# A change to a kernel

A Trainium2 kernel in Tile for eight cores. Each change is traced through the code before it is run; then its result is given, and at the end why.

## The inputs

From the reference program:

~~~python
kernel_name = 'mk_decoder_preln_d1_seqx_r8_fc74ea'
~~~

The reference program's inputs, by name, type and shape, before any split over the cores:

~~~text
x: bfloat16 [128, 64, 128]
ctx_1024: bfloat16 [128, 64, 128]
L0_attn_Wqkv: bfloat16 [128, 3072]
L0_attn_Wo: bfloat16 [1024, 128]
L0_attn_bo: bfloat16 [128]
L0_xattn_Wq: bfloat16 [128, 128]
L0_xattn_Wk: bfloat16 [128, 128]
L0_xattn_Wv: bfloat16 [128, 128]
L0_xattn_Wo: bfloat16 [128, 128]
L0_ffn_gate_w: bfloat16 [16, 128]
L0_ffn_gate_b: bfloat16 [16]
L0_ffn_We1: bfloat16 [16, 128, 64]
L0_ffn_be1: bfloat16 [16, 64]
L0_ffn_We2: bfloat16 [16, 64, 128]
L0_ffn_be2: bfloat16 [16, 128]
L0_ffn_We3: bfloat16 [16, 128, 64]
L0_ffn_be3: bfloat16 [16, 64]
L0_ffn_ws1: bfloat16 [128, 128]
L0_ffn_bs1: bfloat16 [128]
L0_ffn_ws2: bfloat16 [128, 128]
L0_ffn_bs2: bfloat16 [128]
L0_ffn_ws3: bfloat16 [128, 128]
L0_ffn_bs3: bfloat16 [128]
~~~

## The kernel

This version passes the check below.

~~~python
import math
import ml_dtypes
import numpy as np
from concourse import bass, mybir
from concourse.kernels.custom_comms.operand import get_peer_info
from concourse.libnrt import ArmIdentity
F32 = mybir.dt.float32
BF16 = mybir.dt.bfloat16
ACT = mybir.ActivationFunctionType
ALU = mybir.AluOpType
AX = mybir.AxisListType
NCORES = 8
NH = 2
HB = 8
HT = 512
NJ = 4
NEG = -1.0e9
def input_shard_spec():
    ax = ("core_a", "core_b", "hbm")
    return {"x": (ax, None, None), "ctx_1024": (ax, None, None)}
def _consts():
    bf = ml_dtypes.bfloat16
    p = np.arange(128)
    ident = np.eye(128, dtype=np.float32)
    pool = np.zeros((128, 16), np.float32)
    pool[p, (p // 64) * 8 + (p % 64) // 8] = 1.0 / 64.0
    hm = np.zeros((128, 4), np.float32)
    hm[p, (p // 8) % 4] = 1.0
    ca = np.concatenate([ident, pool, hm], axis=1).astype(bf)
    lm = np.zeros((128, 8, 2, 64), np.float32)
    for k in range(64):
        lm[k, :, :, k] = 1.0
    for h in range(16):
        lm[64 + h, h // 2, h % 2, :] = 1.0
    cm = np.zeros((128, 8, 64), np.float32)
    q = np.arange(64)
    cm[:64] = np.where(q[:, None] > q[None, :], NEG, 0.0)[:, None, :]
    cb = np.concatenate([lm.reshape(128, 1024), cm.reshape(128, 512)], axis=1).astype(bf)
    ce = np.zeros((16, 8, 2, 64), np.float32)
    for e in range(16):
        ce[e, e // 2, e % 2, :] = 1.0
    return ca, cb, ce.reshape(16, 1024).astype(bf)
def kernel(tc, ins, outs):
    nc = tc.nc
    ins = {k: v[tuple(slice(None) for _ in v.shape)] for k, v in ins.items()}
    out = outs[0][:, :, :].flatten().rearrange("(r h j p d) -> r h p j d", r=NCORES, h=NH, j=NJ, p=128)
    ca_np, cb_np, ce_np = _consts()
    ca_d = nc.inline_tensor(ca_np, name="cst_a")
    cb_d = nc.inline_tensor(cb_np, name="cst_b")
    ce_d = nc.inline_tensor(ce_np, name="cst_e")
    from contextlib import ExitStack
    with ExitStack() as es:
        cp = es.enter_context(tc.tile_pool(name="const", bufs=1))
        wp = es.enter_context(tc.tile_pool(name="work", bufs=2))
        pw = es.enter_context(tc.tile_pool(name="pwarm", bufs=1, space=bass.MemoryType.PSUM))
        pp = es.enter_context(tc.tile_pool(name="psum", bufs=7, space=bass.MemoryType.PSUM))
        def ps(dtype=F32):
            return pp.tile([128, 512 if dtype == F32 else 1024], dtype, tag="ps", name="ps")
        def ct(shape, dtype, name):
            return cp.tile(shape, dtype, name=name)
        def wt(shape, dtype, name):
            return wp.tile(shape, dtype, name=name)
        xr = ins["x"].flatten().rearrange("(h j p d) -> h p j d", h=NH, j=NJ, p=128)
        cr = ins["ctx_1024"].flatten().rearrange("(h j p d) -> h p j d", h=NH, j=NJ, p=128)
        xin = [ct([128, NJ, 128], BF16, f"xin{h}") for h in range(NH)]
        cin = [ct([128, NJ, 128], BF16, f"cin{h}") for h in range(NH)]
        ca = ct([128, 148], BF16, "ca")
        cb = ct([128, 1536], BF16, "cb")
        ce = ct([128, 1024], BF16, "ce")
        wqkv = ct([128, 3072], BF16, "wqkv")
        wo = ct([128, 8, 128], BF16, "wo")
        xw = ct([128, 4, 128], BF16, "xw")
        we1 = ct([128, 16, 64], BF16, "we1")
        we3 = ct([128, 16, 64], BF16, "we3")
        we2 = ct([128, 8, 128], BF16, "we2")
        ws1 = ct([128, 128], BF16, "ws1")
        ws3 = ct([128, 128], BF16, "ws3")
        ws2 = ct([128, 128], BF16, "ws2")
        gw = ct([16, 128], BF16, "gw")
        gb = ct([128, 16], BF16, "gb")
        bo = ct([1, 128], BF16, "bo")
        b13 = ct([18, 128], BF16, "b13")
        b2a = ct([128, 128], BF16, "b2a")
        nc.sync.dma_start(xin[0][:], xr[0])
        nc.scalar.preload_act_table_set("natural_log_exp_and_others")
        nc.scalar.dma_start(ca[:], ca_d[:, :])
        nc.sync.dma_start(wqkv[:, 0:1024], ins["L0_attn_Wqkv"][:, 0:1024])
        nc.scalar.dma_start(wqkv[:, 1024:2048], ins["L0_attn_Wqkv"][:, 1024:2048])
        nc.sync.dma_start(xin[1][:], xr[1])
        nc.sync.dma_start(wqkv[:, 2048:3072], ins["L0_attn_Wqkv"][:, 2048:3072])
        nc.sync.dma_start(wo[:], ins["L0_attn_Wo"].rearrange("(h p) d -> p h d", p=128))
        nc.gpsimd.dma_start(bo[:], ins["L0_attn_bo"].rearrange("(o d) -> o d", o=1))
        nc.gpsimd.dma_start(xw[:, 1, :], ins["L0_xattn_Wk"][:, :])
        nc.gpsimd.dma_start(xw[:, 2, :], ins["L0_xattn_Wv"][:, :])
        nc.gpsimd.dma_start(xw[:, 0, :], ins["L0_xattn_Wq"][:, :])
        nc.gpsimd.dma_start(xw[:, 3, :], ins["L0_xattn_Wo"][:, :])
        nc.sync.dma_start(cin[0][:], cr[0])
        nc.sync.dma_start(cin[1][:], cr[1])
        nc.sync.dma_start(cb[:], cb_d[:, :])
        nc.sync.dma_start(we1[:], ins["L0_ffn_We1"].rearrange("e d i -> d e i"))
        nc.sync.dma_start(we3[:], ins["L0_ffn_We3"].rearrange("e d i -> d e i"))
        nc.sync.dma_start(we2[:], ins["L0_ffn_We2"].rearrange("(a b) i d -> (b i) a d", b=2))
        nc.sync.dma_start(ws1[:], ins["L0_ffn_ws1"][:, :])
        nc.sync.dma_start(ws3[:], ins["L0_ffn_ws3"][:, :])
        nc.sync.dma_start(ws2[:], ins["L0_ffn_ws2"][:, :])
        nc.sync.dma_start(gw[:], ins["L0_ffn_gate_w"][:, :])
        nc.sync.dma_start(gb[:], ins["L0_ffn_gate_b"].rearrange("(o d) -> o d", o=1).broadcast_to([128, 16]))
        nc.vector.memset(b2a[:], 0.0)
        nc.gpsimd.memset(ce[:].bitcast(F32), 0.0)
        nc.sync.dma_start(ce[0:16, :], ce_d[:, :])
        nc.sync.dma_start(b13[0:8, :], ins["L0_ffn_be1"].rearrange("(a b) i -> a (b i)", b=2))
        nc.sync.dma_start(b13[8:16, :], ins["L0_ffn_be3"].rearrange("(a b) i -> a (b i)", b=2))
        nc.sync.dma_start(b13[16:17, :], ins["L0_ffn_bs1"].rearrange("(o d) -> o d", o=1))
        nc.sync.dma_start(b13[17:18, :], ins["L0_ffn_bs3"].rearrange("(o d) -> o d", o=1))
        nc.sync.dma_start(b2a[0:16, :], ins["L0_ffn_be2"][:, :])
        nc.sync.dma_start(b2a[16:17, :], ins["L0_ffn_bs2"].rearrange("(o d) -> o d", o=1))
        ident = ca[:, 0:128]
        poolm = ca[:, 128:144]
        ones = ct([1, 128], BF16, "ones")
        nc.vector.memset(ones[:], 1.0)
        mhalf = ct([128, NJ], F32, "mhalf")
        nc.vector.memset(mhalf[:], -0.5)
        vaug = [ct([128, HB, 8, 18], BF16, f"vaug{h}") for h in range(NH)]
        vapad = [ct([128, 8, HB, 32], BF16, f"vapad{h}") for h in range(NH)]
        cta = [ct([128, HT], BF16, f"cta{h}") for h in range(NH)]
        for h in range(NH):
            nc.gpsimd.memset(vapad[h][:].bitcast(F32), 0.0)
            nc.gpsimd.memset(vaug[h][:].bitcast(F32), 0.0)
            nc.gpsimd.memset(vaug[h][0:64, :, :, 8:9], 1.0)
            nc.gpsimd.memset(vaug[h][64:128, :, :, 17:18], 1.0)
            nc.gpsimd.memset(cta[h][:].bitcast(F32), 0.0)
            nc.gpsimd.memset(cta[h][0:17, :], 1.0)
        wqT = ct([128, 8, 128], BF16, "wqT")
        wkT = ct([128, 8, 128], BF16, "wkT")
        xwT = ct([128, 4, 128], BF16, "xwT")
        gwT = ct([128, 16], BF16, "gwT")
        b13T = ct([128, 18], F32, "b13T")
        def wprep_x():
            t = ps(BF16)
            for k in range(4):
                nc.tensor.transpose(t[:, k * 128:(k + 1) * 128], xw[:, k, :], ident)
            nc.scalar.copy(xwT[:], t[:, 0:512].rearrange("p (a b) -> p a b", a=4))
        def wprep_a():
            for dst, off in ((wqT, 0), (wkT, 1024)):
                t = ps(BF16)
                for k in range(8):
                    nc.tensor.transpose(t[:, k * 128:(k + 1) * 128], wqkv[:, off + k * 128: off + (k + 1) * 128], ident)
                nc.scalar.copy(dst[:], t[:].rearrange("p (a b) -> p a b", a=8))
        def wprep_f():
            t = ps(BF16)
            nc.tensor.transpose(t[:, 0:16], gw[:], ident[0:16, 0:16])
            nc.tensor.transpose(t[:, 32:50], b13[:], ident[0:18, 0:18])
            nc.vector.tensor_copy(gwT[:], t[:, 0:16])
            nc.vector.tensor_copy(b13T[:], t[:, 32:50])
        def layernorm(src, name, on_pool=False):
            st = wt([128, NJ, 6], F32, "st")
            mv = wt([128, NJ, 2], F32, "mv")
            for j in range(NJ):
                nc.vector.bn_stats(st[:, j, :], src[:, j, :])
            for j in range(NJ):
                nc.vector.bn_aggr(mv[:, j, :], st[:, j, :])
            rs = wt([128, NJ], F32, "rs")
            ve = wt([128, NJ], F32, "ve")
            nc.vector.tensor_scalar(ve[:], mv[:, :, 1], 1e-5, None, op0=ALU.add)
            if on_pool:
                nc.gpsimd.tensor_tensor(rs[:], ve[:], mhalf[:], op=ALU.pow)
            else:
                lv = wt([128, NJ], F32, "lv")
                nc.scalar.activation(lv[:], ve[:], ACT.Ln)
                nc.scalar.activation(rs[:], lv[:], ACT.Exp, scale=-0.5)
            xn = wt([128, NJ, 128], BF16, name)
            for j in range(NJ):
                nc.vector.tensor_scalar(xn[:, j, :], src[:, j, :], mv[:, j, 0:1], rs[:, j:j + 1],
                                        op0=ALU.subtract, op1=ALU.mult)
            return xn
        def transpose4(xn, name, engine):
            t = ps(BF16)
            for j in range(NJ):
                nc.tensor.transpose(t[:, j * 128:(j + 1) * 128], xn[:, j, :], ident)
            o = wt([128, HT], BF16, name)
            if engine == "act":
                nc.scalar.copy(o[:], t[:, 0:512])
            else:
                nc.vector.tensor_copy(o[:], t[:, 0:512])
            return o
        S = [dict() for _ in range(NH)]
        wbank = pw.tile([128, 512], F32, name="wbank")
        zero = ct([128, 512], BF16, "zero")
        nc.vector.memset(zero[:].bitcast(F32), 0.0)
        def warm(src=None, n=1):
            src = zero[:] if src is None else src
            if len(src.shape) > 2:
                names = "abcde"[:len(src.shape) - 1]
                src = src.rearrange("p " + " ".join(names) + " -> p (" + " ".join(names) + ")")
            for _ in range(n):
                nc.tensor.matmul(wbank[:], lhsT=zero[:, 0:128], rhs=src, start=True, stop=True)
        def ctx_prep(h):
            cT = transpose4(cin[h], "ctxT", "act")
            kt = ps()
            nc.tensor.matmul(kt[:], lhsT=xwT[:, 1, :], rhs=cT[:], start=True, stop=True)
            ks = wt([128, HT], BF16, "ks")
            nc.scalar.copy(ks[:], kt[:])
            km = wt([128, HB, 4, 64], BF16, "km")
            for m in range(4):
                nc.gpsimd.tensor_scalar(km[:, :, m, :], ks[:].rearrange("p (b t) -> p b t", b=HB),
                                        ca[:, 144 + m:145 + m], None, op0=ALU.mult)
            for half in range(2):
                vp = ps()
                for bb in range(4):
                    b = half * 4 + bb
                    for h2 in range(2):
                        nc.tensor.matmul(vp[h2 * 64:(h2 + 1) * 64, bb * 128:(bb + 1) * 128],
                                         lhsT=cT[:, b * 64:(b + 1) * 64], rhs=xwT[:, 2, :], start=True, stop=True)
                for h2 in range(2):
                    src = vp[h2 * 64:(h2 + 1) * 64, :].rearrange("p (b c t d) -> p (b c) t d", b=4, c=8, t=2)[:, :, h2, :]
                    dst = vaug[h][h2 * 64:(h2 + 1) * 64, half * 4:half * 4 + 4, :, h2 * 9:h2 * 9 + 8].rearrange(
                        "p b c d -> p (b c) d")
                    nc.scalar.copy(dst, src)
            S[h]["km"] = km
        def attn(h):
            xn = layernorm(xin[h], "xn")
            yield
            xT = transpose4(xn, "xnT", "act")
            pt = ps()
            for j in range(NJ):
                nc.tensor.matmul(pt[:, j * 16:(j + 1) * 16], lhsT=xn[:, j, :], rhs=poolm, start=True, stop=True)
            P = wt([128, 64], BF16, "P")
            nc.vector.tensor_copy(P[:], pt[:, 0:64])
            warm(xT[:])
            yield
            ap_ = ps()
            for k in range(8):
                nc.tensor.matmul(ap_[:, k * 64:(k + 1) * 64], lhsT=wqkv[:, k * 128:(k + 1) * 128], rhs=P[:],
                                 start=True, stop=True)
            ag = wt([128, 8, 64], BF16, "ag")
            nc.scalar.copy(ag[:], ap_[:].rearrange("p (a b) -> p a b", a=8))
            warm(xT[:])
            yield
            par = []
            for wi, (w, nm) in enumerate(((wkT, "pa"), (wqT, "ra"))):
                dst = wt([128, HB, 8, 2, 8], BF16, nm)
                banks = [ps(), ps()]
                for k in range(8):
                    for h2 in range(2):
                        nc.tensor.matmul(banks[h2][:, k * 64:(k + 1) * 64], lhsT=w[h2 * 64:(h2 + 1) * 64, k, :],
                                         rhs=ag[h2 * 64:(h2 + 1) * 64, k, :], start=True, stop=True)
                for h2 in range(2):
                    src = banks[h2][:].rearrange("p (k b i) -> p b k i", k=8, b=HB)
                    if h2 == 0 or wi == 0:
                        nc.scalar.copy(dst[:, :, :, h2, :], src)
                    else:
                        nc.vector.tensor_copy(dst[:, :, :, h2, :], src)
                par.append(dst)
            pa, ra = par
            warm(ag[:])
            yield
            s1 = ps()
            for b in range(HB):
                nc.tensor.matmul(s1[:, b * 64:(b + 1) * 64], lhsT=pa[:, b].rearrange("p k t i -> p (k t i)"),
                                 rhs=xT[:, b * 64:(b + 1) * 64], start=True, stop=True)
            s2 = ps()
            for b in range(HB):
                j, b2 = b // 2, b % 2
                nc.tensor.matmul(s2[b2 * 64:(b2 + 1) * 64, j * 128:(j + 1) * 128], lhsT=xT[:, b * 64:(b + 1) * 64],
                                 rhs=ra[:, b].rearrange("p k t i -> p (k t i)"), start=True, stop=True)
            yield
            def softmax(s, n, m, nm):
                mx = wt([128, n], F32, nm + "m")
                v = s[:].rearrange("p (n m) -> p n m", n=n)
                nc.vector.tensor_reduce(mx[:], v, axis=AX.X, op=ALU.max)
                d = wt([128, n, m], F32, nm + "d")
                nc.vector.tensor_tensor(d[:], v, mx[:].unsqueeze(2).broadcast_to([128, n, m]), op=ALU.subtract)
                e = wt([128, n, m], BF16, nm + "e")
                nc.scalar.activation(e[:], d[:], ACT.Exp)
                sm = wt([128, n], F32, nm + "s")
                nc.vector.tensor_reduce(sm[:], e[:], axis=AX.X, op=ALU.add)
                rc = wt([128, n], F32, nm + "r")
                nc.vector.reciprocal(rc[:], sm[:])
                return e, rc
            e1, r1 = softmax(s1, 8, 64, "a")
            e2, r2 = softmax(s2, 64, 8, "b")
            warm(ra[:, 0:4], 2)
            warm(e1[:], 2)
            p2 = wt([128, 64, 8], BF16, "p2")
            nc.vector.tensor_tensor(p2[:], e2[:], r2[:].unsqueeze(2).broadcast_to([128, 64, 8]), op=ALU.mult)
            yield
            def tr(src, nm):
                t = ps(BF16)
                for j in range(NJ):
                    nc.tensor.transpose(t[:, j * 128:(j + 1) * 128], src[:, j * 128:(j + 1) * 128], ident)
                o = wt([128, NJ, 128], BF16, nm)
                nc.scalar.copy(o[:], t[:, 0:512].rearrange("p (a b) -> p a b", a=NJ))
                return o
            p1T = tr(e1[:].rearrange("p n m -> p (n m)"), "p1T")
            p2T = tr(p2[:].rearrange("p n m -> p (n m)"), "p2T")
            yield
            warm(e2[:], 2)
            ub = [ps(), ps()]
            for j in range(NJ):
                for b2 in range(2):
                    r = slice(b2 * 64, (b2 + 1) * 64)
                    nc.tensor.matmul(ub[b2][:, j * 128:(j + 1) * 128], lhsT=xn[r, j, :], rhs=p1T[r, j, :],
                                     start=True, stop=True)
            uT = wt([128, 16, NJ, 2, 8], BF16, "uT")
            for b2 in range(2):
                src = ub[b2][:].rearrange("p (j h i) -> p h j i", j=NJ, h=16)
                nc.scalar.copy(uT[:, :, :, b2, :], src)
            yield
            warm(p1T[:], 1)
            va = ps()
            for hh in range(16):
                k, h2 = hh // 2, hh % 2
                nc.tensor.matmul(va[h2 * 64:(h2 + 1) * 64, k * 64:(k + 1) * 64],
                                 lhsT=wqkv[:, 2048 + hh * 64:2048 + (hh + 1) * 64],
                                 rhs=uT[:, hh].rearrange("p j t i -> p (j t i)"), start=True, stop=True)
            for h2 in range(2):
                r = slice(h2 * 64, (h2 + 1) * 64)
                for u in range(2):
                    src = va[r, :].rearrange("p (g u b i) -> p g u b i", g=4, u=2, b=HB)[:, :, u]
                    dst = vapad[h][r].rearrange("p (g u) b c -> p g u b c", u=2)[:, :, u, :, u * 16 + h2 * 8:u * 16 + h2 * 8 + 8]
                    nc.scalar.copy(dst, src)
            yield
            warm(uT[:, 0:8], 1)
            ys = wt([128, HB, 128], BF16, "ys")
            for half in range(2):
                y = ps()
                for bb in range(4):
                    b = half * 4 + bb
                    for u in range(2):
                        for g in range(4):
                            nc.tensor.matmul(y[g * 32:(g + 1) * 32, bb * 128:(bb + 1) * 128],
                                             lhsT=vapad[h][:, 2 * g + u, b, :], rhs=wo[:, 2 * g + u, :],
                                             start=(u == 0), stop=(u == 1), tile_position=(0, 32 * g))
                nc.vector.tensor_tensor(ys[:, half * 4:half * 4 + 4, :], y[:].rearrange("p (b d) -> p b d", b=4),
                                        r1[:, half * 4:half * 4 + 4].unsqueeze(2).broadcast_to([128, 4, 128]), op=ALU.mult)
            yield
            warm(p2T[:], 1)
            ao = ps()
            nc.tensor.matmul(ao[:], lhsT=ones[:], rhs=bo[:].unsqueeze(1).broadcast_to([1, 4, 128]), start=True, stop=False,
                             skip_group_check=True)
            for b in range(HB):
                j, b2 = b // 2, b % 2
                nc.tensor.matmul(ao[b2 * 64:(b2 + 1) * 64, j * 128:(j + 1) * 128],
                                 lhsT=p2T[:, j, b2 * 64:(b2 + 1) * 64], rhs=ys[:, b, :], start=False, stop=True,
                                 skip_group_check=True)
            x1 = wt([128, NJ, 128], F32, "x1")
            nc.vector.tensor_tensor(x1[:], ao[:].rearrange("p (j d) -> p j d", j=NJ), xin[h][:], op=ALU.add)
            S[h]["x1"] = x1
        def xattn(h):
            x1, km = S[h]["x1"], S[h]["km"]
            xn = layernorm(x1, "xn")
            yield
            xT = transpose4(xn, "xnT", "act")
            yield
            qp = ps()
            nc.tensor.matmul(qp[:], lhsT=xwT[:, 0, :], rhs=xT[:], start=True, stop=True)
            qT = wt([128, HT], BF16, "qT")
            nc.scalar.copy(qT[:], qp[:])
            yield
            cmask = cb[:, 1024:1536]
            pts = []
            for quad in range(2):
                banks = [ps() for _ in range(4)]
                for g in range(4):
                    for u in range(2):
                        nc.tensor.matmul(banks[g][:, u * 256:(u + 1) * 256],
                                         lhsT=cb[:, (2 * g + u) * 128:(2 * g + u + 1) * 128],
                                         rhs=cmask[:, quad * 256:(quad + 1) * 256],
                                         start=(u == 0), stop=False, skip_group_check=True)
                for bb in range(4):
                    b = quad * 4 + bb
                    for u in range(2):
                        for g in range(4):
                            r = slice(32 * g, 32 * g + 32)
                            nc.tensor.matmul(banks[g][:, u * 256 + bb * 64:u * 256 + (bb + 1) * 64],
                                             lhsT=km[r, b, 2 * u:2 * u + 2, :].rearrange("p t k -> p (t k)"),
                                             rhs=qT[r, b * 64:(b + 1) * 64],
                                             start=False, stop=True, skip_group_check=True, tile_position=(32 * g, 0))
                yield
                p = wt([128, 4, 2, 4, 64], BF16, "pt")
                for g in range(4):
                    nc.scalar.activation(p[:, g].rearrange("p u b q -> p (u b q)"), banks[g][:], ACT.Exp,
                                         scale=1.0 / math.sqrt(8.0))
                pts.append(p)
            yield
            conc = wt([128, NJ, 128], BF16, "conc")
            for quad in range(2):
                av = ps()
                for bb in range(4):
                    b = quad * 4 + bb
                    jj, b2 = bb // 2, bb % 2
                    for k in range(8):
                        g, u = k // 2, k % 2
                        nc.tensor.matmul(av[b2 * 64:(b2 + 1) * 64, jj * 144 + k * 18:jj * 144 + (k + 1) * 18],
                                         lhsT=pts[quad][:, g, u, bb, :], rhs=vaug[h][:, b, k, :], start=True, stop=True)
                v = av[:, 0:288].rearrange("p (n c) -> p n c", c=9)
                rc = wt([128, 32], F32, "rcx")
                nc.vector.reciprocal(rc[:], v[:, :, 8])
                nc.vector.tensor_tensor(conc[:, quad * 2:quad * 2 + 2, :].rearrange("p j (h d) -> p (j h) d", d=8),
                                        v[:, :, 0:8], rc[:].unsqueeze(2).broadcast_to([128, 32, 8]), op=ALU.mult)
            yield
            cT = transpose4(conc, "concT", "act")
            yield
            xo = ps()
            for j in range(NJ):
                nc.tensor.matmul(xo[:, j * 128:(j + 1) * 128], lhsT=cT[:, j * 128:(j + 1) * 128], rhs=xwT[:, 3, :],
                                 start=True, stop=True)
            x2 = wt([128, NJ, 128], F32, "x2")
            nc.vector.tensor_tensor(x2[:], xo[:].rearrange("p (j d) -> p j d", j=NJ), x1[:], op=ALU.add)
            S[h]["x2"] = x2
        gbe = ct([128, 16], F32, "gbe")
        eps_i = ct([128, 16], F32, "eps_i")
        def gate_const():
            for e in range(16):
                nc.gpsimd.memset(eps_i[:, e:e + 1], -e * 2.0 ** -26)
            nc.gpsimd.tensor_tensor(gbe[:], gb[:], eps_i[:], op=ALU.add)
        GJ = NH * NJ
        def gate(xTs):
            V = nc.vector
            gp = ps()
            for h in range(NH):
                while xTf[h] is None:
                    yield
                for j in range(NJ):
                    nc.tensor.matmul(gp[:, (h * NJ + j) * 16:(h * NJ + j + 1) * 16], lhsT=xTs[h][:, j * 128:(j + 1) * 128],
                                     rhs=gwT[:], start=True, stop=True)
            g3 = gp[:, 0:128].rearrange("p (j e) -> p j e", e=16)
            mx = wt([128, GJ], F32, "gmx")
            V.tensor_reduce(mx[:], g3, axis=AX.X, op=ALU.max)
            yield
            d = wt([128, GJ, 16], F32, "gd")
            V.tensor_tensor(d[:], g3, mx[:].unsqueeze(2).broadcast_to([128, GJ, 16]), op=ALU.subtract)
            P = nc.gpsimd
            th = wt([128, GJ, 16], F32, "gth")
            nc.scalar.activation(th[:], d[:], ACT.Tanh, scale=0.5)
            yield
            rd = wt([128, GJ, 16], F32, "grd")
            V.tensor_scalar(rd[:], th[:], -1.0, 1.0, op0=ALU.mult, op1=ALU.add)
            V.reciprocal(rd[:], rd[:])
            nm = wt([128, GJ, 16], F32, "gnm")
            P.tensor_scalar(nm[:], th[:], 1.0, None, op0=ALU.add)
            yield
            e = wt([128, GJ, 16], F32, "ge")
            P.tensor_tensor(e[:], nm[:], rd[:], op=ALU.mult)
            s8 = wt([128, GJ, 8], F32, "gs8")
            P.tensor_tensor(s8[:], e[:, :, 0:8], e[:, :, 8:16], op=ALU.add)
            s4 = wt([128, GJ, 4], F32, "gs4")
            P.tensor_tensor(s4[:], s8[:, :, 0:4], s8[:, :, 4:8], op=ALU.add)
            s2 = wt([128, GJ, 2], F32, "gs2")
            P.tensor_tensor(s2[:], s4[:, :, 0:2], s4[:, :, 2:4], op=ALU.add)
            sm = wt([128, GJ], F32, "gs")
            P.tensor_tensor(sm[:], s2[:, :, 0], s2[:, :, 1], op=ALU.add)
            yield
            rc = wt([128, GJ], F32, "gr")
            V.reciprocal(rc[:], sm[:])
            orig = wt([128, GJ, 16], F32, "gorig")
            P.tensor_tensor(orig[:], e[:], rc[:].unsqueeze(2).broadcast_to([128, GJ, 16]), op=ALU.mult)
            sc = wt([128, GJ, 16], F32, "gsc")
            P.tensor_tensor(sc[:], orig[:], gbe[:].unsqueeze(1).broadcast_to([128, GJ, 16]), op=ALU.add)
            yield
            v4 = sc[:].rearrange("p j (g c d) -> p (j g) c d", c=2, d=2)
            hi = wt([128, GJ * 4, 2], F32, "ghi")
            lo = wt([128, GJ * 4, 2], F32, "glo")
            V.tensor_tensor(hi[:], v4[:, :, :, 0], v4[:, :, :, 1], op=ALU.max)
            V.tensor_tensor(lo[:], v4[:, :, :, 0], v4[:, :, :, 1], op=ALU.min)
            t1 = wt([128, GJ * 4], F32, "gt1")
            t2 = wt([128, GJ * 4], F32, "gt2")
            t3 = wt([128, GJ * 4], F32, "gt3")
            V.tensor_tensor(t1[:], hi[:, :, 0], hi[:, :, 1], op=ALU.max)
            V.tensor_tensor(t2[:], hi[:, :, 0], hi[:, :, 1], op=ALU.min)
            V.tensor_tensor(t3[:], lo[:, :, 0], lo[:, :, 1], op=ALU.max)
            V.tensor_tensor(t2[:], t2[:], t3[:], op=ALU.max)
            gs = wt([128, GJ, 4], F32, "ggs")
            V.tensor_tensor(gs[:].rearrange("p j g -> p (j g)"), t1[:], t2[:], op=ALU.add)
            yield
            def second(v, nm):
                q4 = v.rearrange("p j (c d) -> p j c d", d=2)
                h_ = wt([128, GJ, 2], F32, nm + "h")
                l_ = wt([128, GJ, 2], F32, nm + "l")
                V.tensor_tensor(h_[:], q4[:, :, :, 0], q4[:, :, :, 1], op=ALU.max)
                V.tensor_tensor(l_[:], q4[:, :, :, 0], q4[:, :, :, 1], op=ALU.min)
                u1 = wt([128, GJ], F32, nm + "u")
                u2 = wt([128, GJ], F32, nm + "v")
                V.tensor_tensor(u1[:], h_[:, :, 0], h_[:, :, 1], op=ALU.min)
                V.tensor_tensor(u2[:], l_[:, :, 0], l_[:, :, 1], op=ALU.max)
                V.tensor_tensor(u1[:], u1[:], u2[:], op=ALU.max)
                return u1
            kth = second(gs[:], "gk")
            keep = wt([128, GJ, 4], F32, "gkeep")
            V.tensor_tensor(keep[:], gs[:], kth[:].unsqueeze(2).broadcast_to([128, GJ, 4]), op=ALU.is_ge)
            pen = wt([128, GJ * 4], F32, "gpen")
            V.tensor_scalar(pen[:], keep[:].rearrange("p j g -> p (j g)"), 1.0, 1.0e9, op0=ALU.subtract, op1=ALU.mult)
            yield
            ms = wt([128, GJ, 16], F32, "gms")
            V.tensor_tensor(ms[:].rearrange("p j (g c) -> p (j g) c", g=4), sc[:].rearrange("p j (g c) -> p (j g) c", g=4),
                            pen[:].unsqueeze(2).broadcast_to([128, GJ * 4, 4]), op=ALU.add)
            f1_ = wt([128, GJ, 4], F32, "gf1")
            f2_ = wt([128, GJ, 4], F32, "gf2")
            V.tensor_tensor(f1_[:].rearrange("p j g -> p (j g)"), t1[:], pen[:], op=ALU.add)
            V.tensor_tensor(f2_[:].rearrange("p j g -> p (j g)"), t2[:], pen[:], op=ALU.add)
            yield
            m2 = second(f1_[:], "gq")
            w2_ = wt([128, GJ, 2], F32, "gw2")
            V.tensor_tensor(w2_[:], f2_[:, :, 0:2], f2_[:, :, 2:4], op=ALU.max)
            w1_ = wt([128, GJ], F32, "gw1")
            V.tensor_tensor(w1_[:], w2_[:, :, 0], w2_[:, :, 1], op=ALU.max)
            V.tensor_tensor(m2[:], m2[:], w1_[:], op=ALU.max)
            yield
            sel = wt([128, GJ, 16], F32, "gsel")
            V.tensor_tensor(sel[:], ms[:], m2[:].unsqueeze(2).broadcast_to([128, GJ, 16]), op=ALU.is_ge)
            P.tensor_tensor(cmb[:], orig[:], sel[:], op=ALU.mult)
            yield
        cmb = ct([128, NH * NJ, 16], BF16, "gcmb")
        def gate_t():
            for h in range(NH):
                t = ps(BF16)
                for j in range(NJ):
                    nc.tensor.transpose(t[0:16, j * 128:(j + 1) * 128], cmb[:, h * NJ + j, :], ident)
                nc.scalar.copy(cta[h][0:16, :], t[0:16, 0:512])
        xTf = [None, None]
        hh0 = [[None] * 9 for _ in range(NH)]
        def f0(h):
            xn = layernorm(S[h]["x2"], "xn3", on_pool=True)
            yield
            xTf[h] = transpose4(xn, "xT3", "act")
            yield
        def f1(h):
            xT = xTf[h]
            for k in [8] + list(range(8)):
                w1 = we1[:, 2 * k:2 * k + 2, :].rearrange("p a b -> p (a b)") if k < 8 else ws1[:]
                w3 = we3[:, 2 * k:2 * k + 2, :].rearrange("p a b -> p (a b)") if k < 8 else ws3[:]
                c1 = k if k < 8 else 16
                c3 = 8 + k if k < 8 else 17
                h1 = ps()
                nc.tensor.matmul(h1[:], lhsT=w1, rhs=xT[:], start=True, stop=True)
                h3 = ps()
                nc.tensor.matmul(h3[:], lhsT=w3, rhs=xT[:], start=True, stop=True)
                s = wp.tile([128, HT], BF16, name="silu", bufs=4)
                nc.scalar.activation(s[:], h1[:], ACT.Silu, bias=b13T[:, c1:c1 + 1])
                hh = cp.tile([128, HT], BF16, name=f"hh{h}_{k}")
                if k % 3 == 1:
                    z = wp.tile([128, HT], BF16, name="z3", bufs=3)
                    nc.scalar.activation(z[:], h3[:], ACT.Identity, bias=b13T[:, c3:c3 + 1])
                    nc.gpsimd.tensor_tensor(hh[:], z[:], s[:], op=ALU.mult)
                else:
                    nc.vector.scalar_tensor_tensor(hh[:], h3[:], b13T[:, c3:c3 + 1], s[:], op0=ALU.add, op1=ALU.mult)
                hh0[h][k] = hh
                yield
        def f2(h):
            ct_ = cta[h]
            y = ps()
            for j in range(NJ):
                nc.tensor.matmul(y[:, j * 128:(j + 1) * 128], lhsT=ct_[:, j * 128:(j + 1) * 128], rhs=b2a[:],
                                 start=(j == 0), stop=False, skip_group_check=True)
            for j in range(NJ):
                nc.tensor.matmul(y[:, j * 128:(j + 1) * 128], lhsT=hh0[h][8][:, j * 128:(j + 1) * 128], rhs=ws2[:],
                                 start=False, stop=False, skip_group_check=True)
            yield
            for k in range(8):
                cx = ps()
                nc.tensor.matmul(cx[:], lhsT=ce[:, k * 128:(k + 1) * 128], rhs=ct_[:], start=True, stop=True)
                hh = wp.tile([128, HT], BF16, name="hhc", bufs=4)
                if k % 4 == 3:
                    nc.vector.tensor_tensor(hh[:], cx[:], hh0[h][k][:], op=ALU.mult)
                else:
                    cs = wp.tile([128, HT], BF16, name="cs", bufs=4)
                    nc.scalar.copy(cs[:], cx[:])
                    eng = nc.vector if k % 4 == 1 else nc.gpsimd
                    eng.tensor_tensor(hh[:], hh0[h][k][:], cs[:], op=ALU.mult)
                for j in range(NJ):
                    nc.tensor.matmul(y[:, j * 128:(j + 1) * 128], lhsT=hh[:, j * 128:(j + 1) * 128], rhs=we2[:, k, :],
                                     start=False, stop=(k == 7), skip_group_check=True)
                yield
            nc.vector.tensor_tensor(xo_[h][:], y[:].rearrange("p (j d) -> p j d", j=NJ), S[h]["x2"][:], op=ALU.add)
        xo_ = [ct([128, NJ, 128], BF16, f"xo{h}") for h in range(NH)]
        got = [nc.dram_tensor(f"got{h}", [NCORES - 1, HT, 128], BF16) for h in range(NH)]
        out_c = outs[0][:, :, :].flatten().rearrange("(r h p f) -> h p r f", r=NCORES, h=NH, p=128)
        def run(*gens):
            live = list(gens)
            n = 0
            while live:
                for e in list(live):
                    if e[0] > n and len(live) > 1:
                        continue
                    if next(e[1], live) is live:
                        live.remove(e)
                n += 1
        def pre():
            wprep_x()
            yield
            for h in range(NH):
                ctx_prep(h)
                yield
            wprep_f()
            gate_const()
            yield
        groups = [list(range(NCORES))]
        by_rank = {a.logical: a for a in (ArmIdentity(k, n=128) for k in range(128))}
        warm(n=8)
        wprep_a()
        run((0, attn(0)), (3, attn(1)), (6, pre()))
        run((0, xattn(0)), (3, xattn(1)))
        with tc.manual_schedule(engines={mybir.EngineType.PE}):
            f00 = f0(0)
            for _ in f00:
                pass
            run((0, gate(xTf)), (0, f0(1)), (0, f1(0)), (5, f1(1)))
            gate_t()
        def send(cc, h):
            nc.scalar.dma_start(out[0, h], xo_[h][:])
            for arm in tc.SwitchCoreId([mybir.EngineType.Pool, mybir.EngineType.SP], n=128):
                r = arm.logical % 8
                chip = [by_rank[arm.logical - r + k] for k in range(NCORES)]
                if r:
                    peer = get_peer_info(arm.pa, chip[0].pa)
                    cc.remote_dma(got[h][r - 1].rearrange("(j p) d -> p j d", p=128), xo_[h][:], remote_sem=cc.sems[h],
                                  pid=peer.peer_pid, routing_id=peer.peer_routing_id, dma_engine_mask=peer.peer_dma_mask)
                else:
                    total = sum(bin(get_peer_info(c.pa, arm.pa).peer_dma_mask).count("1") for c in chip[1:])
                    cc.wait_entry_barrier(synchronizes=[])
                    cc.wait_inc(cc.sems[h], total, acquire=[got[h][:]])
                    nc.sync.dma_start(out_c[h][:, 1:], got[h][:, :, :].flatten().rearrange("(r p f) -> p r f", p=128, f=512))
        with tc.collective(replica_groups=groups, shared_outs=[g[:] for g in got], sems=2) as cc:
            def tail(h):
                yield from f2(h)
                send(cc, h)
            run((0, tail(0)), (4, tail(1)))
~~~

## The check

Each version is built for the chip and then run in the instruction-level simulator with its race detector on. The run must end, and the outputs must be finite and agree with the reference within bounds. A version can fail by a data race, a semaphore race, a deadlock, NaN or inf, wrong values, a read of memory that it has not written, or a refusal by the build. The simulator fills memory that was never written with NaN and refuses most reads of bytes that still belong to an earlier tile. Tile gives a tile its slot at its first write; tiles of one tag take their slots in the order in which the code first writes them, while other ready work may be reordered; a deadlock over slots is found when the kernel is built. The race detector takes semaphore waits and drains, with what follows from them, as order. Queue order serves between TensorE's matmuls and transposes, except in the row-tile case below; on another engine it does not order a compute instruction's write after an earlier compute instruction's read, whatever the distance. It also counts as data races, when nothing orders them, two engines on one PSUM bank and 32-partition quadrant, reads included; two matmuls from different row tiles of one tiling mode into one bank and quadrant; and two Pool instructions in which different Q7 cores both read or both write the same 16 partitions, the cores being counted from each operand's start partition. A wait on an engine's compute instruction covers its earlier compute instructions. Most reads of SBUF or PSUM bytes last written under another tensor's name are refused, padding included.

## Change 1, to the kernel above

~~~diff
--- before.py
+++ after.py
@@ -377,7 +377,7 @@
                                              rhs=qT[r, b * 64:(b + 1) * 64],
                                              start=False, stop=True, skip_group_check=True, tile_position=(32 * g, 0))
                 yield
-                p = wt([128, 4, 2, 4, 64], BF16, "pt")
+                p = wp.tile([128, 4, 2, 4, 64], BF16, name="pt", bufs=4)
                 for g in range(4):
                     nc.scalar.activation(p[:, g].rearrange("p u b q -> p (u b q)"), banks[g][:], ACT.Exp,
                                          scale=1.0 / math.sqrt(8.0))
@@ -598,8 +598,8 @@
         by_rank = {a.logical: a for a in (ArmIdentity(k, n=128) for k in range(128))}
         warm(n=8)
         wprep_a()
-        run((0, attn(0)), (3, attn(1)), (6, pre()))
-        run((0, xattn(0)), (3, xattn(1)))
+        run((0, attn(0)), (1, attn(1)), (6, pre()))
+        run((0, xattn(0)), (1, xattn(1)))
         with tc.manual_schedule(engines={mybir.EngineType.PE}):
             f00 = f0(0)
             for _ in f00:
~~~

### Trace

1. Hunk one: the tag "pt" (tile [128, 4, 2, 4, 64] BF16, 4096 bytes per partition) goes from the work pool's default of 2 slots to 4. Hunk two: the start offset of `attn(1)` goes from 3 to 1, and that of `xattn(1)` from 3 to 1. This alters the order in which the code writes first touches of tag "ps" (7 PSUM banks).

2. Space. "pt" grows by 2 × 4096 = 8192 bytes. Const pool, bytes per partition: xin and cin 4×1024 = 4096; ca 296; cb 3072; ce 2048; wqkv 6144; wo 2048; xw 1024; we1, we3, we2 6144; ws 768; small ones about 1.2 KiB; vaug 2×2304 = 4608; vapad 2×4096 = 8192; cta 2048; wqT, wkT 4096; xwT 1024; zero 1024; hh 18×1024 = 18432; xo 2048; small rest about 1 KiB. This is near 69 KiB. Work pool at 2 slots: st, mv, xn, xnT, ctxT, ks, km (4096), P, ag, pa, ra (2048 each), softmax d 2048 twice and e 1024 twice, p2, p1T, p2T, uT 2048, ys 2048, x1, x2 2048, qT, conc, concT, xn3, xT3, gate tiles about 6 KiB: about 38 KiB per slot set, so 76 KiB, plus pt 16 KiB, silu, z3, hhc, cs 15 KiB. The total is near 176 KiB, against about 208 KiB usable; the margin is far more than 5 KiB.

3. How `run` steps: an entry is skipped while `e[0] > n and len(live) > 1`. In trip 0 only attn(0) runs: the layernorm. In trip 1 attn(0) runs transpose, P and `warm`; attn(1) runs its layernorm. Trip 2: attn(0) does ag, attn(1) transpose and P. The lag is one stage.

4. PSUM in attn. Does any generator hold "ps" tiles across a yield? `s1`, `s2` are written, then `yield`, then read by softmax: 2 banks. With lag 1, attn(0) at trip 5 runs softmax(s1, s2) and then attn(1) writes its s1, s2. Stage four ("pa"/"ra") takes 4 banks and drains them within the stage. Slot order: attn(0) s1, s2 at trip 4, attn(1)'s four banks after. Their readers never need a later tile of attn(1). At no point are more than 7 banks required to be held at once: 2 plus 4 is 6.

5. pre() from trip 6: wprep_x, ctx_prep. ctx_prep allocates transpose, kt, two vp, each drained in the stage. attn(0) at trip 6 does the two `tr`; attn(1) softmax. No holder blocks them.

6. xattn PSUM, the tight place. Per quad 4 banks are written, then `yield`, then read by activation. Stages: 0 layernorm, 1 transpose, 2 qp, 3 quad 0 matmuls, 4 Exp of quad 0 then quad 1 matmuls, 5 Exp of quad 1, 6 conc. Trip 3: xattn(0) takes 4 banks; xattn(1), at its stage 2, takes qp (1), drained. Trip 4: xattn(0) issues Exp on its quad 0, then its quad 1 takes 4 banks; xattn(1) at stage 3 takes 4 more before the code writes xattn(0)'s Exp of quad 1 at trip 5. Undrained in code order: 4 + 4 = 8 against `bufs=7`.

7. Is that 8 a cycle? The eighth tile, xattn(1)'s banks[3], needs a release of one of the seven before it. The oldest of the eight is xattn(0)'s quad 1 banks[0], whose reader is `nc.scalar.activation(p[:, g]...)` written later in trip 5. That Exp depends on the quad 1 matmuls, on PE before xattn(1)'s matmuls, and on a "pt" slot. Were issue in strict code order, the PE would stop at the eighth bank while the Exp is on ACT, another queue, free to run. The PE queue waits on a semaphore that ACT raises; ACT's Exp needs only PE work already issued. No cycle, provided the scheduler can take a later ACT instruction ahead of the blocked PE one; "other ready work may be reordered" says it can, and manual_schedule for PE does not cover this region.

8. Do slots of ACT order interfere? Between the blocked matmul and that Exp, ACT has nothing; xattn(1)'s qT copy comes before both (trip 3, done). Trip 5 order: xattn(0) Exp quad 1 (pt second tile); xattn(1) Exp quad 0 (third), quad 1 matmuls; trip 6 xattn(0) conc reads its pts. With 2 "pt" slots the third tile would wait for conc, which comes after; `bufs=4` gives all four tiles slots, 2 quads × 2 halves. So hunk one covers this.

9. Trip 5: xattn(1) Exp quad 0, then four banks for quad 1, while xattn(0)'s quad 1 banks have been read in code. Four held. Trip 6: xattn(0) takes two `av`, 6 held. Trip 7 transposes: fine.

10. Two-slot work tags with lag 1. "xn": attn(0) and attn(1) each one, read until `ub`; xattn(0)'s comes third, after both finish. "lv", "rs", "ve": consumed in stage. "xnT" read by s1, s2 in stage four; only two allocated in the phase. "conc", "rcx": two per stage, drained. "km": written in pre for both halves, read by xattn; no third. "x1" and "x2": one per half, two slots. "ys", "uT": one per half. Within one half no tag takes more than two tiles live across the other's needs.

11. Data orderings: `vaug`, `vapad` are per half; bank pairs in different engines are ordered by Tile per tensor. The row-tile matmuls in xattn each write their own `banks[g]`; the change moves none of them to another tile. The preceding mask matmul spans full rows, sharing the bank as before.

12. Values: no operand changes. Forecast: a pass is likely. The riskiest access is the eighth "ps" bank in trip 4, closed by the Exp on `nc.scalar` depending only on PE work already issued and on a "pt" slot that `bufs=4` leaves free. The residual is a build-time slot deadlock.

Verdict before the run: it passes the check (chance of passing: 77 in 100).

### Result

The version passed the check.

## Why change 1 passed

A near version deadlocked:

~~~text
concourse.bass_interp.DeadlockException: Deadlock detected!
Tile pt_1071 (needed by I-1072, InstActivation from kernel.py::382) is waiting for a slot of tag 'pt' (without tag= or offset=, a tile's tag is its name) of pool 'work' (bufs=2); all of that tag's slots are held by pt_1066, pt_973.
Tile ps_1079 (needed by I-1086, InstMatmult from kernel.py::366) is waiting for a slot of tag 'ps' (without tag= or offset=, a tile's tag is its name) of pool 'psum' (bufs=7); all of that tag's slots are held by ps_1022, ps_1023, ps_1024, ps_1025, ps_1076, ps_1077, ps_1078.
If the tiles on a line above must be live at the same time, raise bufs= for their tag or give some of them another tag.
[cut]
~~~

From that version to this one:

~~~diff
--- before.py
+++ after.py
@@ -378,5 +378,5 @@
                                              start=False, stop=True, skip_group_check=True, tile_position=(32 * g, 0))
                 yield
-                p = wt([128, 4, 2, 4, 64], BF16, "pt")
+                p = wp.tile([128, 4, 2, 4, 64], BF16, name="pt", bufs=4)
                 for g in range(4):
                     nc.scalar.activation(p[:, g].rearrange("p u b q -> p (u b q)"), banks[g][:], ACT.Exp,
~~~

With `xattn(1)` one trip behind, the tight place is trip 5. In code order `xattn(0)` exponentiates quad 1 into the second "pt" tile, then `xattn(1)` exponentiates quad 0 into the third and fills four banks for its quad 1. The first two "pt" tiles are released only by the `av` matmuls of `xattn(0)`, in trip 6.

The near version has two slots. Its message shows pt_1071 waiting on pt_973 and pt_1066. The numbers make it the third tile behind the first two: between pt_1066 and pt_1071 there is room for just the four Exps of one quad, and pt_1071 is followed at once by its own four and by ps_1076. Without it the Exp cannot run, so ps_1022 to ps_1025, the four quad 0 banks of `xattn(1)`, stay held. ps_1076 to ps_1078 take the other three, and ps_1079 finds none. The `av` tiles that would free "pt" come after ps_1079 in the "ps" order, so the cycle closes.

The rule is the check's: tiles of one tag are first written in code order. `p = wp.tile([128, 4, 2, 4, 64], BF16, name="pt", bufs=4)` gives each of the 2 × 2 "pt" tiles of the phase its own slot. The Exp then needs only finished matmuls, and the banks drain.

In the starting kernel the offset of 3 protected two slots: the first Exp of `xattn(1)` came in trip 7, after the `av` matmuls of trip 6.

On a chip. No chip run of this version is shown, and a pass in the simulator leaves that open.

The trace in hindsight. The forecast was right. Step 8 decided it: with two slots the third "pt" tile waits for `conc`.

Step 12 misplaces the risk: it calls the eighth "ps" bank of trip 4 the riskiest access. The "pt" slot it names there is indeed free, but with two slots as well as with four. That bank is freed by the Exp into the second "pt" tile, which two slots also hold; the near version got past it and stuck in trip 5. Step 9 passed trip 5 on "Four held" without joining the "pt" wait to the "ps" order, where 4 + 4 banks meet 7.

Step 10 is false in ""conc", "rcx": two per stage": `conc` is allocated once per half; only `rcx` is two.

Step 2 counts low: by the printed shapes one slot set of the work pool, without "pt" and the tags with their own `bufs`, is about 43 KiB rather than 38, so the total is nearer 185 KiB than 176; its conclusion that the tiles fit still holds.

The result settles the residual doubt about a slot deadlock, and it shows that the tiles fit. No step rested on left-out lines.

To carry over. When two generators are moved closer together, list for each tag how many tiles are first written before the last reader of the oldest. Then check whether that reader itself needs a tile that comes later in another full tag, as `av` did in "ps".
